# A change to a kernel

A Trainium2 kernel in raw Bass. Each change is traced through the code before it is run; then its result is given, and at the end why.

## The inputs

From the reference program:

~~~python
kernel_name = 'mk_gnn_preln_d2_gnn_r8_bb2b6b'
~~~

The reference program's inputs, by name, type and shape:

~~~text
x: float32 [6250, 128]
src: int32 [200000]
dst: int32 [200000]
edge_attr_64: float32 [200000, 64]
L0_gnn_W1: float32 [128, 64]
L0_gnn_b1: float32 [64]
L0_gnn_W2: float32 [64, 128]
L0_gnn_b2: float32 [128]
L1_gnn_We1: float32 [64, 128]
L1_gnn_be1: float32 [128]
L1_gnn_We2: float32 [128, 128]
L1_gnn_be2: float32 [128]
L1_gnn_Wlin: float32 [128, 128]
L1_gnn_Wn1: float32 [128, 128]
L1_gnn_bn1: float32 [128]
L1_gnn_Wn2: float32 [128, 128]
L1_gnn_bn2: float32 [128]
~~~

## The kernel

This version passes the check below. Parts that the changes do not touch are left out, as marked.

~~~python
import concourse.bass as bass
from concourse import mybir
from contextlib import ExitStack
fp32 = mybir.dt.float32
bf16 = mybir.dt.bfloat16
int32 = mybir.dt.int32
ALU = mybir.AluOpType
ACT = mybir.ActivationFunctionType
AX = mybir.AxisListType
P = 128
N_NODES, N_EDGES = 6250, 200000
F, HID, RBF = 128, 64, 64
NB = -(-N_NODES // P)
LAST_ROWS = N_NODES - (NB - 1) * P
W = 16
NW = NB * P // W
WB = P // W
WC = W * NB
CB = 7
CHUNKS = NB // CB
T = 2
UE = P * T
Q = 4
U = Q * T
GE = P * U
G = -(-N_EDGES // GE)
RING = 4
ITERS = G // RING
HALVES = -(-G // P)
FULL1 = N_EDGES // GE - P
TAIL = N_EDGES - (P + FULL1) * GE
G1 = G - P
UNITS = G * Q
NC = G * U
WP = NW // 4
FAR = 1024
EXACT = 256
PAD_DST = NB * P - 1
PARTS = 3
TW = PARTS * HID
EPS = 1e-5
# ... lines 42 to 44 left out
def gnn_kernel(nc, x, src, dst, edge_attr, W1, b1, W2, b2, We1, be1, We2, be2, Wlin, Wn1, bn1, Wn2, bn2, out):
    ctx = ExitStack()
    with ctx:
        def sb(name, shape, dt):
            return ctx.enter_context(nc.sbuf_tensor(name, shape, dt))
        def sem(name):
            return ctx.enter_context(nc.semaphore(name))
        gcn_table = [nc.dram_tensor(f"gcn_table{i}", (NB * P, TW), bf16, kind="Internal").ap() for i in range(2)]
        adjacency = nc.dram_tensor("adjacency", (NB, P, WB * WC), bf16, kind="Internal").ap()
        lin_table = nc.dram_tensor("lin_table", (NB * P, F), fp32, kind="Internal").ap()
# ... lines 55 to 58 left out
        neg_base = sb("neg_base", [P, NB], fp32)
# ... lines 60 to 88 left out
        ADJ = 2 * WB * WC
        shared1 = sb("shared1", [P, 2 * ADJ // 4], fp32)
        shared2 = sb("shared2", [P, 2 * ADJ // 4], fp32)
        shared3 = sb("shared3", [P, 3 * NC], fp32)
        def part(mem, at, n, dt=fp32):
            v = mem[:, at:at + n]
            return v if dt is fp32 else v.bitcast(dt)
        def halves(v):
            return v.rearrange("p (k e) -> p k e", k=HALVES)
        RAW = HALVES * GE
        raw_d = halves(part(shared1, 0, RAW, int32))
        raw_s = halves(part(shared1, RAW, RAW, int32))
        raw_f = halves(part(shared1, 2 * RAW, RAW))
        dst_i = part(shared1, RAW, NC, int32)
        tmp_i = part(shared1, 0, NC, int32)
        pre = agg
        HOT = 2 * HALVES * Q * WP + UNITS + WC
        adj = [part(m, i * ADJ // 4, ADJ // 4, bf16) for m in (shared1, shared2) for i in range(2)]
        sq = part(shared2, 0, CB * F).rearrange("p (b f) -> p b f", f=F)
        dlo = part(shared2, CB * F, NC // 2, bf16)
        dhi = part(shared2, CB * F + NC // 2, NC // 2, bf16)
        idx_all = sb("idx_all", [P, NC], int32)
        dst_f = sb("dst_f", [P, NC], fp32)
        key = part(shared3, 0, NC)
        src_lo = part(shared3, NC, NC)
        key_b = part(shared3, 2 * NC, NC)
        um_i = sb("um_i", [P, 2, HALVES * Q], int32)
        um_f = sb("um_f", [P, 2, HALVES * Q], fp32)
        um_w = part(pre, 0, 2 * HALVES * Q * WP).rearrange("p (c w) -> p c w", w=WP)
        mm_i = sb("mm_i", [P, 2 * HALVES], int32)
        mm_f = sb("mm_f", [P, 2 * HALVES], fp32)
        unit_i = part(pre, 2 * HALVES * Q * WP, UNITS, int32)
        win_i = sb("win_i", [P, 4], int32)
        win_f = sb("win_f", [P, 4], fp32)
        win_lo = sb("win_lo", [P, 4], fp32)
        win_hi = sb("win_hi", [P, 4], fp32)
        win_t = sb("win_t", [P, 4], fp32)
        windows = sb("windows", [1, 2, NW], int32)
        iota_i = part(pre, HOT + P * U + NB * U, P, int32)
        col_i = part(pre, 2 * HALVES * Q * WP + UNITS, WC, int32)
        col_h = sb("col_h", [P, WC], mybir.dt.float16)
        iota_b = sb("iota_b", [P, P], bf16)
        blk_key = sb("blk_key", [P, NB], fp32)
        tile_lo = sb("tile_lo", [P, T, P], bf16)
        tile_col = sb("tile_col", [P, T, WC], bf16)
        counts = sb("counts", [P, NW], fp32)
        most = sb("most", [P, 1], fp32)
        over_f = sb("over_f", [1, 1], fp32)
        over_i = sb("over_i", [1, 1], int32)
        bounds = sb("bounds", [1, 2 * HALVES * P], int32)
        idx = sb("idx", [P, RING, U], int32)
        gat_w = part(shared2, 0, RING * U * F)
        gat = gat_w.rearrange("p (s u f) -> p s u f", s=RING, u=U)
        gat_b = gat_w.bitcast(bf16).rearrange("p (s c) -> p s c", s=RING)
        ea = part(shared2, RING * U * F, RING * U * RBF).rearrange("p (s c) -> p s c", s=RING)
        hch_in = part(shared2, CB * F, CB * HID).rearrange("p (b c) -> p b c", b=CB)
        hist_lo = part(pre, HOT, P * U, bf16).rearrange("p (s d u) -> p s d u", s=2, u=U)
        hist_hi = part(pre, HOT + P * U, NB * U, bf16).rearrange("p (s d u) -> p s d u", s=2, u=U)
        hot_b = part(shared3, 0, P * U // 2, bf16).rearrange("p (d u) -> p d u", u=U)
        dl_b = sb("dl_b", [P, U], bf16)
        dl_f = sb("dl_f", [P, U], fp32)
        hot_f = part(shared3, 0, U * P).rearrange("p (u d) -> p u d", u=U)
        ea_t = part(shared3, U * P, 4 * P)
        act_t = part(shared3, U * P + 4 * P, 8 * P).rearrange("p (h e) -> p h e", h=2)
        msg = part(shared3, U * P + 12 * P, 8 * F).rearrange("p (h i f) -> p h i f", h=2, i=4)
        c0 = sb("c0", [P, CB, F], fp32)
        c1 = sb("c1", [P, CB, F], fp32)
        hch = sb("hch", [P, CB, F], fp32)
        CHT = 3 * NC - CB * P
        assert CHT >= max(2 * NC, U * P + 12 * P + 8 * F)
        cht = part(shared3, CHT, CB * P).rearrange("p (b q) -> p b q", q=P)
        st = sb("st", [P, 4, CB], fp32)
        pa = ctx.enter_context(nc.psum_tensor("pa", [P, 2, 512], fp32))
        pb = ctx.enter_context(nc.psum_tensor("pb", [P, 2, 512], fp32))
        pc = ctx.enter_context(nc.psum_tensor("pc", [P, 512], fp32))
        pd = ctx.enter_context(nc.psum_tensor("pd", [P, 512], fp32))
        pa_f = pa[:, :, :].rearrange("p a b -> p (a b)")
        pb_f = pb[:, :, :].rearrange("p a b -> p (a b)")
        banks = [pa[:, 0, :], pa[:, 1, :], pb[:, 0, :], pb[:, 1, :]]
        deg_ps = pd[:, 0:NB]
        win_ps = [pa, pb]
# ... lines 170 to 178 left out
        act_done = sem("act_done")
        raw_fp = sem("raw_fp")
        turned = sem("turned")
        turned_out = sem("turned_out")
        mm_ready = sem("mm_ready")
        row_ready = sem("row_ready")
        bounds_ready = sem("bounds_ready")
        um_ready = sem("um_ready")
        um_rows = sem("um_rows")
        win_cols = sem("win_cols")
        win_rows = sem("win_rows")
        windows_ready = sem("windows_ready")
        tile_hot = [sem(f"tile_hot{t}") for t in range(T)]
        tile_used = [sem(f"tile_used{t}") for t in range(T)]
        win_ready = sem("win_ready")
        win_out = sem("win_out")
        adj_stored = [sem(f"adj_stored{i}") for i in range(2)]
        adj_loaded = [sem(f"adj_loaded{i}") for i in range(4)]
        sums_ready = [sem(f"sums_ready{i}") for i in range(2)]
        sums_out = [sem(f"sums_out{i}") for i in range(2)]
        most_ready = sem("most_ready")
        most_row = sem("most_row")
        over_ready = sem("over_ready")
        hist_hot = sem("hist_hot")
        hist_used = sem("hist_used")
        deg_ready = sem("deg_ready")
        class Node:
            def __init__(self, n):
                self.var = sem(f"{n}_var")
                self.std = sem(f"{n}_std")
                self.h = sem(f"{n}_h")
                self.turned = sem(f"{n}_turned")
                self.ht = sem(f"{n}_ht")
                self.mm = sem(f"{n}_mm")
                self.out = sem(f"{n}_out")
                self.stored = sem(f"{n}_stored")
        ln1, lin2, ln2 = Node("ln1"), Node("lin2"), Node("ln2")
# ... lines 216 to 220 left out
            def __init__(self, n):
                self.idx_ready = sem(f"{n}_idx_ready")
                self.gathered = [sem(f"{n}_gathered{s}") for s in range(RING)]
                self.rows_used = sem(f"{n}_rows_used")
                self.hot = sem(f"{n}_hot")
                self.summed = sem(f"{n}_summed")
                self.added = sem(f"{n}_added")
# ... lines 228 to 233 left out
        hid_mm = sem("hid_mm")
        hid_act = sem("hid_act")
        w_mm = sem("w_mm")
        msg_ready = sem("msg_ready")
        passed = sem("passed")
        shared_free = sem("shared_free")
        N_W = 17
        N_POOL = 11
        block = ctx.enter_context(nc.Block())
        def window_spans(eng, regs, b):
            for m in range(2):
                eng.load(regs[m * WB:(m + 1) * WB], windows[0:1, m, bass.ds(b * WB, WB)])
            return [(eng.snap(regs[w], min_val=0, max_val=UNITS - 1), eng.snap(regs[WB + w], min_val=1, max_val=UNITS))
                    for w in range(WB)]
        def first_block(eng, g):
            return eng.value_load(bounds[0:1, bass.ds(g, 1)], min_val=0, max_val=NB - 1)
        def end_block(eng, g):
            return eng.value_load(bounds[0:1, bass.ds(g + HALVES * P, 1)], min_val=1, max_val=NB)
        @block.sync
        def _(sp):
            sp.wait_ge(raw_set, 2)
            for raw, arr in ((raw_d, dst), (raw_s, src)):
                sp.dma_start(raw[:, 0, :], arr[0:P * GE].rearrange("(p e) -> p e", e=GE)).then_inc(raw_loaded, 16)
                sp.dma_start(raw[0:FULL1, 1, :],
                             arr[P * GE:(P + FULL1) * GE].rearrange("(p e) -> p e", e=GE)).then_inc(raw_loaded, 16)
# ... lines 259 to 263 left out
            def row(v, n):
                return v.rearrange("(a n) -> a n", a=1).to_broadcast([n, v.shape[0]])
# ... lines 266 to 272 left out
            for to, of in loads:
                sp.dma_start(to, of).then_inc(w_loaded, 16)
            def store_adj(b, i):
                sp.wait_ge(win_out, (b + 1) * WB + 2)
                sp.dma_start(adjacency[bass.ds(b, 1), :, :].rearrange("a p c -> p (a c)"), adj[i]).then_inc(adj_stored[i], 16)
            store_adj(0, 0)
            with sp.Fori(0, NB // 2) as it:
# ... lines 280 to 284 left out
            def store_table(i):
                sp.wait_ge(split_ready[i], CHUNKS)
                sp.dma_start(gcn_table[i].rearrange("(b p) c -> p b c", p=P), table_sb[:, :, :]).then_inc(table_stored[i], 16)
            with sp.If_ne(over, 0):
                store_table(0)
                store_table(1)
            with sp.Else():
                def load_adj(b, i):
                    sp.dma_start(adj[i], adjacency[bass.ds(b, 1), :, :].rearrange("a p c -> p (a c)")).then_inc(adj_loaded[i], 16)
                sp.wait_ge(adj_stored[0], 16 * (NB // 2 + 1))
                sp.wait_ge(adj_stored[1], 16 * (NB // 2))
# ... lines 296 to 306 left out
            with sp.Fori(0, CHUNKS) as c:
                sp.wait_ge(ln2.out, c + 1)
                sp.dma_start(rows[:, bass.ds(c * CB, CB), :], c1[:, :, :]).then_inc(ln2.stored, 16)
            def load_ea(g, s):
                rows = edge_attr[bass.ds(g * GE, GE), :].rearrange("(q p t) f -> p q (t f)", q=Q, t=T)
                sp.dma_start(ea[:, s, :].rearrange("p (q c) -> p q c", q=Q), rows).then_inc(ea_loaded[s], 16)
# ... lines 313 to 329 left out
            with sp.Fori(0, CHUNKS - 1) as c:
                sp.wait_ge(down.out, c + 1)
                sp.dma_start(out[bass.ds(c * (CB * P), CB * P), :].rearrange("(b p) f -> p b f", p=P),
                             c1[:, :, :]).then_inc(out_stored, 16)
            sp.wait_ge(down.out, CHUNKS)
            sp.dma_start(out[(NB - CB) * P:(NB - 1) * P, :].rearrange("(b p) f -> p b f", p=P),
                         c1[:, 0:CB - 1, :]).then_inc(out_stored, 16)
            sp.dma_start(out[(NB - 1) * P:N_NODES, :], c1[0:LAST_ROWS, CB - 1, :]).then_inc(out_stored, 16)
            sp.wait_ge(out_stored, 16 * (CHUNKS + 1))
        @block.gpsimd
        def _(pool):
            pool.memset(raw_d[:, 1, :], PAD_DST).then_inc(raw_set, 1)
            pool.iota(raw_s[:, 1, :], pattern=[[1, GE]], base=0, channel_multiplier=0).then_inc(raw_set, 1)
            pool.memset(xr[:, NB - 1, :], 0.0).then_inc(raw_set, 1)
            pool.iota(iota_i[:, :], pattern=[[1, P]], base=0, channel_multiplier=0).then_inc(pool_consts, 1)
            pool.iota(base_i[:, :], pattern=[[-P, NB]], base=0, channel_multiplier=0).then_inc(pool_consts, 1)
            pool.memset(ident[:, :], 0.0).then_inc(pool_consts, 1)
            pool.memset(ones3[:, :], 1.0).then_inc(pool_consts, 1)
            pool.memset(zeros_b[:, :], 0.0).then_inc(pool_consts, 1)
            pool.memset(eps_col[:, :], EPS).then_inc(pool_consts, 1)
            pool.iota(col_i[:, :], pattern=[[1, WC]], base=0, channel_multiplier=0).then_inc(pool_consts, 1)
            pool.iota(win_i[:, :], pattern=[[WP, 4]], base=0, channel_multiplier=1).then_inc(pool_consts, 1)
            pool.iota(unit_i[:, 0:Q * P], pattern=[[1, Q], [Q, P]], base=0, channel_multiplier=0).then_inc(pool_consts, 1)
            pool.iota(unit_i[:, Q * P:UNITS], pattern=[[1, Q], [Q, G1]], base=Q * P, channel_multiplier=0).then_inc(pool_consts, 1)
            pool.wait_ge(pool_consts, N_POOL - 1)
            pool.affine_select(out=ident[:, :], in_=ident[:, :], compare_op=ALU.not_equal, fill=1.0, base=0,
                               pattern=[[-1, P]], channel_multiplier=1).then_inc(pool_consts, 1)
            def gather(ps, table, dest, s):
                for j in range(U):
                    pool.indirect_dma_start(
                        out=dest(s, j), out_offset=None, in_=table,
                        in_offset=bass.IndirectOffsetOnAxis(ap=idx[:, s, j:j + 1], axis=0)).then_inc(ps.gathered[s], 16)
            def edge_pass(ps, table, dest):
                for s in range(RING):
                    pool.wait_ge(ps.idx_ready, s + 1)
                    gather(ps, table, dest, s)
                with pool.Fori(1, ITERS) as it:
                    for s in range(RING):
                        pool.wait_ge(ps.idx_ready, it * RING + (s + 1))
                        pool.wait_ge(ps.rows_used, it * RING + (s - RING + 1))
                        pool.sem_inc(passed, 1)
                        gather(ps, table, dest, s)
            pool.wait_ge(over_ready, 1)
            over = pool.alloc_register("over_pool")
            pool.load(over, over_i[0:1, 0:1])
            with pool.If_ne(over, 0):
                for i in range(2):
                    pool.wait_ge(table_stored[i], 16)
                    edge_pass(gcn[i], gcn_table[i], lambda s, j: gat_b[:, s, j * TW:(j + 1) * TW])
            pool.wait_ge(ln2.stored, 16 * CHUNKS)
            edge_pass(lin, lin_table, lambda s, j: gat[:, s, j, :])
        @block.scalar
        def _(act):
            mine = act.alloc_register("act_steps")
            act.reg_mov(mine, 0)
            def step(ins):
                ins.then_inc(act_done, 1)
                act.reg_add(mine, mine, 1)
                act.wait_ge(act_done, mine)
# ... lines 389 to 391 left out
            def transposes_out(nd, c, n):
                act.wait_ge(nd.turned, c + 1)
                act.wait_ge(nd.mm, c)
                act.activation(cht[0:n, :, :], pa_f[0:n, 0:CB * P].rearrange("p (b q) -> p b q", q=P),
                               ACT.Copy).then_inc(nd.ht, 1)
            def std(nd, c):
                act.wait_ge(nd.var, c + 1)
                act.activation(st[:, 2, :], st[:, 1, :], ACT.Sqrt, bias=eps_col[:, :], scale=1.0 / F).then_inc(nd.std, 1)
            act.wait_ge(pool_consts, N_POOL)
            with act.Fori(0, CHUNKS) as c:
                std(ln1, c)
                transposes_out(ln1, c, P)
                act.wait_ge(ln1.mm, c + 1)
                act.activation(tmsg[:, bass.ds(c * CB, CB), :],
                               pb[:, 0, 0:CB * HID].rearrange("p (b q) -> p b q", q=HID), ACT.Copy).then_inc(ln1.out, 1)
            act.wait_ge(deg_ready, 1)
            act.activation(deg_sb[:, :], deg_ps, ACT.Sqrt, bias=1.0).then_inc(deg_ready, 1)
            def next_idx(ps, g, s):
                act.activation(idx[:, s, :], idx_all[:, bass.ds(g * U, U)], ACT.Copy).then_inc(ps.idx_ready, 1)
            def first_idx(ps):
                for s in range(RING):
                    next_idx(ps, s, s)
            def after_gather(ps, it, s):
                act.wait_ge(ps.gathered[s], (it + 1) * (16 * U))
                next_idx(ps, (it + 1) * RING + s, s)
# ... lines 417 to 419 left out
            def sums_copy(i, b, bank):
                act.wait_ge(sums_ready[i], b + 1)
                act.activation(agg_gcn[:, bass.ds(b, 1), :].rearrange("p a c -> p (a c)"), bank[:, 0:TW],
                               ACT.Copy).then_inc(sums_out[i], 1)
            def build_block(b, i, stored, first=False):
                if not first:
                    act.wait_ge(adj_stored[i], stored)
                for w in range(WB):
                    n = b * WB + w
                    act.wait_ge(win_ready, n + 1)
                    act.activation(adj[i][:, w * WC:(w + 1) * WC].rearrange("p (h c) -> p h c", h=2),
                                   win_ps[w % 2][:, :, 0:WC // 2], ACT.Copy,
                                   accum_out=counts[:, bass.ds(n, 1)]).then_inc(win_out, 1)
                    if w == 1 and not first:
                        sums_copy(0, b - 1, sums[1 - i])
            act.wait_ge(shared_free, 1)
            build_block(0, 0, 0, first=True)
            with act.Fori(0, NB // 2) as it:
# ... lines 438 to 443 left out
            def gather_idx(i):
                first_idx(gcn[i])
                with act.Fori(0, ITERS - 1) as it:
                    for s in range(RING):
                        after_gather(gcn[i], it, s)
                for s in range(RING):
                    act.wait_ge(gcn[i].gathered[s], ITERS * 16 * U)
# ... lines 451 to 453 left out
            with act.Else():
                act.wait_ge(split_ready[1], CHUNKS)
                with act.Fori(0, NB // 4) as it:
                    for i in range(4):
# ... lines 458 to 467 left out
            def edge_act(g):
                act.wait_ge(ea_turned, g + 1)
                act.wait_ge(hid_mm, g)
                act.activation(ea_t[:, :], pd[:, :], ACT.Copy).then_inc(ea_out, 1)
                act.wait_ge(hid_mm, g + 1)
                act.wait_ge(w_mm, g)
                act.activation(act_t[:, :, :], pa[:, :, :], ACT.Silu, bias=be1_col[:, :]).then_inc(hid_act, 1)
# ... lines 475 to 489 left out
        def _(dve):
            mine = dve.alloc_register("dve_steps")
            dve.reg_mov(mine, 0)
            def step(ins):
                ins.then_inc(dve_done, 1)
                dve.reg_add(mine, mine, 1)
                dve.wait_ge(dve_done, mine)
            def bc(ap, n):
                return ap.rearrange("p (b a) -> p b a", a=1).to_broadcast([P, ap.shape[1], n])
            def lanes(t, g, n):
                return t[:, bass.ds(g * U, U)].rearrange("p (a u) -> p a u", a=1).to_broadcast([P, n, U])
            dve.wait_ge(pool_consts, N_POOL - 1)
            step(dve.tensor_copy(iota_f[:, :], iota_i[:, :]))
            step(dve.tensor_copy(iota_u[:, :, :], bc(iota_i[:, :], U)))
            step(dve.tensor_copy(neg_base[:, :], base_i[:, :]))
            step(dve.tensor_copy(iota_b[:, :], iota_i[:, :]))
            step(dve.tensor_copy(col_h[:, :], col_i[:, :]))
            step(dve.tensor_scalar(blk_key[:, :], neg_base[:, :], float(NB), None, ALU.mult))
            step(dve.tensor_copy(win_f[:, :], win_i[:, :]))
            dve.wait_ge(raw_loaded, 16 * 6)
            dve.tensor_copy(raw_f[:, :, :], raw_d[:, :, :]).then_inc(raw_fp, 1)
            by_unit = raw_d.rearrange("p k (q e) -> p (k q) e", q=Q)
            for m, op in enumerate((ALU.min, ALU.max)):
                step(dve.tensor_reduce(um_i[:, m, :], by_unit, AX.X, op))
                step(dve.tensor_reduce(mm_i[:, m * HALVES:(m + 1) * HALVES],
                                       um_i[:, m, :].rearrange("p (k q) -> p k q", q=Q), AX.X, op))
            step(dve.tensor_scalar(um_i[:, :, :], um_i[:, :, :], 4, None, ALU.arith_shift_right))
            step(dve.tensor_copy(um_f[:, :, :], um_i[:, :, :]))
            dve.tensor_copy(um_w[:, :, :], bc(um_f[:, :, :].rearrange("p m c -> p (m c)"), WP)).then_inc(um_ready, 1)
            step(dve.tensor_scalar(mm_i[:, :], mm_i[:, :], 7, None, ALU.arith_shift_right))
            step(dve.tensor_copy(mm_f[:, :], mm_i[:, :]))
            dve.tensor_scalar(mm_f[:, HALVES:2 * HALVES], mm_f[:, HALVES:2 * HALVES], 1.0, None, ALU.add).then_inc(mm_ready, 1)
            dve.wait_ge(row_ready, 1)
            dve.tensor_copy(bounds[:, :], row_ps).then_inc(bounds_ready, 1)
            def turned_copy(n, m, to):
                k, r = m // 2, m % 2
                gs = P if k == 0 else G1
                view = to[:, k * GE:k * GE + gs * U].rearrange("p (g j) -> p j g", j=U)[:, 4 * r:4 * r + 4, :]
                dve.wait_ge(turned, n + 1)
                dve.tensor_copy(view, banks[m].rearrange("p (j g) -> p j g", g=P)[:, :, 0:gs]).then_inc(turned_out, 1)
            for m in range(4):
                turned_copy(m, m, dst_f[:, :])
            for m in range(4):
                turned_copy(4 + m, m, idx_all[:, :])
            dve.wait_ge(turned_out, 8)
            step(dve.tensor_copy(dst_i, dst_f[:, :]))
            step(dve.tensor_scalar(tmp_i, dst_i, P - 1, None, ALU.bitwise_and))
            step(dve.tensor_copy(dlo, tmp_i))
            step(dve.tensor_scalar(tmp_i, dst_i, 7, None, ALU.arith_shift_right))
            step(dve.tensor_copy(dhi, tmp_i))
            step(dve.tensor_scalar(tmp_i, idx_all[:, :], P - 1, None, ALU.bitwise_and))
            step(dve.tensor_copy(src_lo, tmp_i))
            step(dve.tensor_scalar(tmp_i, idx_all[:, :], 7, None, ALU.arith_shift_right))
            dve.scalar_tensor_tensor(key, dst_f[:, :], float(NB), tmp_i, ALU.mult, ALU.add).then_inc(shared_free, 1)
            dve.wait_ge(shared_free, 1)
            dve.wait_ge(um_rows, 1)
            some = c0[0:WP, :, :].rearrange("p b f -> p (b f)")[:, 0:UNITS]
            which = c1[0:WP, :, :].rearrange("p b f -> p (b f)")[:, 0:UNITS]
            for i in range(4):
                step(dve.tensor_scalar(some, pa_f[0:WP, 0:UNITS], win_f[0:WP, i:i + 1], None, ALU.is_le))
                step(dve.scalar_tensor_tensor(some, pb_f[0:WP, 0:UNITS], win_f[0:WP, i:i + 1], some, ALU.is_ge, ALU.mult))
                step(dve.scalar_tensor_tensor(which, unit_i[0:WP, :], float(-FAR), some, ALU.add, ALU.mult))
                step(dve.tensor_reduce(win_lo[0:WP, i:i + 1], which, AX.X, ALU.min))
                step(dve.scalar_tensor_tensor(which, unit_i[0:WP, :], 1.0, some, ALU.add, ALU.mult))
                step(dve.tensor_reduce(win_hi[0:WP, i:i + 1], which, AX.X, ALU.max))
            step(dve.tensor_scalar(win_lo[0:WP, :], win_lo[0:WP, :], float(FAR), float(UNITS - 1), ALU.add, ALU.min))
            step(dve.tensor_scalar(win_t[0:WP, :], win_lo[0:WP, :], 1.0, None, ALU.add))
            dve.tensor_tensor(win_hi[0:WP, :], win_hi[0:WP, :], win_t[0:WP, :], ALU.max).then_inc(win_cols, 1)
            dve.wait_ge(win_rows, 1)
            dve.tensor_copy(windows[:, :, :], pa[0:1, :, 0:NW]).then_inc(windows_ready, 1)
            dve.wait_ge(w_loaded, 16 * (N_W - 3))
            dve.wait_ge(pool_consts, N_POOL)
            step(dve.tensor_copy(be2_hi[:, :], be2_rows[:, :]))
            step(dve.tensor_tensor(be2_res[:, :], be2_rows[:, :], be2_hi[:, :], ALU.subtract))
            step(dve.tensor_copy(be2_mid[:, :], be2_res[:, :]))
            step(dve.tensor_tensor(be2_lo[:, :], be2_res[:, :], be2_mid[:, :], ALU.subtract))
            step(dve.tensor_scalar(be2_res[:, :], be2_hi[:, :], ident[0:PARTS, 0:1], None, ALU.mult))
            step(dve.scalar_tensor_tensor(be2_res[:, :], be2_mid[:, :], ident[0:PARTS, 1:2], be2_res[:, :], ALU.mult, ALU.add))
            step(dve.scalar_tensor_tensor(be2_res[:, :], be2_lo[:, :], ident[0:PARTS, 2:3], be2_res[:, :], ALU.mult, ALU.add))
            for i in range(4):
                dve.tensor_copy(be2_parts[:, i, :], be2_res[:, :]).then_inc(consts, 1)
            def layernorm_relu(nd, c, rows):
                step(dve.tensor_reduce(st[:, 0, :], rows, AX.X, ALU.add))
                step(dve.tensor_scalar(st[:, 0, :], st[:, 0, :], -1.0 / F, None, ALU.mult))
                step(dve.tensor_tensor(c0[:, :, :], rows, bc(st[:, 0, :], F), ALU.add))
                step(dve.tensor_tensor(sq, c0[:, :, :], c0[:, :, :], ALU.mult))
                dve.tensor_reduce(st[:, 1, :], sq, AX.X, ALU.add).then_inc(nd.var, 1)
                dve.wait_ge(nd.std, c + 1)
                step(dve.reciprocal(st[:, 3, :], st[:, 2, :]))
                dve.wait_ge(nd.turned, c)
                dve.scalar_tensor_tensor(hch[:, :, :], c0[:, :, :], 0.0, bc(st[:, 3, :], F), ALU.max, ALU.mult).then_inc(nd.h, 1)
                dve.wait_ge(nd.h, c + 1)
            dve.wait_ge(x_loaded, 32)
# ... lines 583 to 595 left out
            def split_out(i, c, tm):
                t = table_sb[:, bass.ds(c * CB, CB), :]
                dve.sem_inc(passed, 1)
                step(dve.tensor_copy(t[:, :, 0:HID], tm))
                dve.sem_inc(passed, 1)
                step(dve.tensor_tensor(c0[:, :, 0:HID], tm, t[:, :, 0:HID], ALU.subtract))
                dve.sem_inc(passed, 1)
                step(dve.tensor_copy(t[:, :, HID:2 * HID], c0[:, :, 0:HID]))
                dve.tensor_tensor(t[:, :, 2 * HID:3 * HID], c0[:, :, 0:HID], t[:, :, HID:2 * HID],
                                  ALU.subtract).then_inc(split_ready[i], 1)
                dve.wait_ge(split_ready[i], c + 1)
            dve.wait_ge(ln1.out, CHUNKS)
            with dve.Fori(0, CHUNKS) as c:
                tm = tmsg[:, bass.ds(c * CB, CB), :]
# ... lines 610 to 613 left out
            def gcn_pass(ps):
                dve.reg_mov(pairs, 0)
                with dve.Fori(0, G) as g:
                    first, end = first_block(dve, g), end_block(dve, g)
                    with dve.Fori(first, end) as b:
                        step(dve.tensor_scalar(dl_b[:, :], dst_f[:, bass.ds(g * U, U)], neg_base[:, bass.ds(b, 1)], None, ALU.add))
                        dve.tensor_tensor(hot_b, iota_u[:, :, :],
                                          dl_b[:, :].rearrange("p (a u) -> p a u", a=1).to_broadcast([P, P, U]),
                                          ALU.is_equal).then_inc(ps.hot, 1)
                        dve.reg_add(pairs, pairs, 1)
                        dve.wait_ge(ps.summed, pairs)
                        a = agg_gcn[:, bass.ds(b, 1), :].rearrange("p a c -> p (a c)")
                        dve.tensor_tensor(a, a, pc[:, 0:TW], ALU.add).then_inc(ps.added, 1)
                    dve.sem_inc(ps.rows_used, 1)
                dve.wait_ge(ps.added, pairs)
                dve.sem_inc(passed, 1)
            units = dve.alloc_register("units_dve")
            dve.reg_mov(units, 0)
            ranges = [dve.alloc_register(f"range_dve{i}") for i in range(2 * WB)]
            dve.wait_ge(windows_ready, 1)
            def build_block(b):
                spans = window_spans(dve, ranges, b)
                step(dve.tensor_scalar(key_b, key, blk_key[:, bass.ds(b, 1)], None, ALU.add))
                dve.sem_inc(passed, 1)
                for w in range(WB):
                    with dve.Fori(*spans[w]) as u:
                        dve.reg_add(units, units, 1)
                        for t in range(T):
                            at = bass.ds(u * T + t, 1)
                            dve.wait_ge(tile_used[t], units)
                            dve.sem_inc(passed, 1)
                            dve.tensor_scalar(tile_lo[:, t, :], iota_b[:, :], src_lo[:, at], None, ALU.is_equal)
                            dve.tensor_scalar(tile_col[:, t, :], col_h[:, :], key_b[:, at], float(-WC * w),
                                              ALU.subtract, ALU.is_equal).then_inc(tile_hot[t], 1)
                dve.wait_ge(tile_hot[T - 1], units)
                dve.sem_inc(passed, 1)
            with dve.Fori(0, NB) as b:
                build_block(b)
            dve.wait_ge(win_out, NW + 2)
            dve.tensor_reduce(most[:, :], counts[:, :], AX.X, ALU.max).then_inc(most_ready, 1)
            dve.wait_ge(most_row, 1)
            step(dve.tensor_reduce(over_f[:, :], pa[0:1, 0, 0:P], AX.X, ALU.max))
            dve.tensor_scalar(over_i[:, :], over_f[:, :], float(EXACT), None, ALU.is_ge).then_inc(over_ready, 1)
            dve.wait_ge(over_ready, 1)
            over = dve.alloc_register("over_dve")
            dve.load(over, over_i[0:1, 0:1])
            dve.wait_ge(sums_out[0], NB + 2)
            with dve.If_ne(over, 0):
                step(dve.memset(agg[:, :], 0.0))
                dve.sem_inc(passed, 1)
                gcn_pass(gcn[0])
                dve.wait_ge(table_stored[0], 16)
            def gcn_sum(c):
                blocks = bass.ds(c * CB, CB)
                a = agg_gcn[:, blocks, :]
                tm = tmsg[:, blocks, :]
                step(dve.tensor_tensor(c0[:, :, 0:HID], a[:, :, 0:HID], a[:, :, HID:2 * HID], ALU.add))
                step(dve.tensor_tensor(c0[:, :, 0:HID], c0[:, :, 0:HID], a[:, :, 2 * HID:3 * HID], ALU.add))
                step(dve.tensor_tensor(c0[:, :, 0:HID], c0[:, :, 0:HID], tm, ALU.add))
                step(dve.tensor_tensor(c0[:, :, 0:HID], c0[:, :, 0:HID], bc(dinv[:, blocks], HID), ALU.mult))
                return tm, a
            def all_rows(ap):
                return ap.rearrange("p (a n) -> p a n", a=1).to_broadcast([P, CB, ap.shape[1]])
# ... lines 677 to 688 left out
            with dve.Fori(0, CHUNKS) as c:
                rows = xr[:, bass.ds(c * CB, CB), :]
                tm, a = gcn_sum(c)
                dve.wait_ge(lin2.turned, c)
                dve.tensor_copy(hch_in[:, :, :], c0[:, :, 0:HID]).then_inc(lin2.h, 1)
                step(dve.tensor_tensor(rows, rows, all_rows(b2_all[:, :]), ALU.add))
                dve.wait_ge(lin2.mm, c + 1)
# ... lines 696 to 703 left out
            def lin_group(g, it, s):
# ... lines 705 to 708 left out
                for h in range(2):
                    dve.tensor_tensor(msg[:, h, :, :], pb[:, h, :].rearrange("p (i f) -> p i f", f=F),
                                      rows[:, h, :, :], ALU.mult).then_inc(msg_ready, 1)
                dve.wait_ge(msg_ready, g * 2 + 2)
                dve.sem_inc(lin.rows_used, 1)
                with dve.Fori(first, end) as b:
                    step(dve.tensor_scalar(dl_f[:, :], dst_f[:, bass.ds(g * U, U)], neg_base[:, bass.ds(b, 1)], None, ALU.add))
                    dve.tensor_tensor(hot_f[:, :, :], iota_f[:, :].rearrange("p (a d) -> p a d", a=1).to_broadcast([P, U, P]),
                                      bc(dl_f[:, :], P), ALU.is_equal).then_inc(lin.hot, 1)
                    dve.reg_add(pairs, pairs, 1)
                    dve.wait_ge(lin.summed, pairs)
                    a = agg_lin[:, bass.ds(b, 1), :].rearrange("p a c -> p (a c)")
                    dve.tensor_tensor(a, a, pc[:, 0:F], ALU.add).then_inc(lin.added, 1)
            with dve.Fori(0, ITERS) as it:
                for s in range(RING):
# ... lines 724 to 726 left out
            with dve.Fori(0, CHUNKS) as c:
                blocks = bass.ds(c * CB, CB)
                dve.wait_ge(up.turned, c)
                dve.sem_inc(passed, 1)
                dve.tensor_copy(c0[:, :, :], agg_lin[:, blocks, :]).then_inc(up.h, 1)
                dve.wait_ge(down.mm, c + 1)
                dve.wait_ge(out_stored, c * 16)
                dve.tensor_tensor(c1[:, :, :], xr[:, blocks, :], pa_f[:, 0:CB * F].rearrange("p (b q) -> p b q", q=F),
                                  ALU.add).then_inc(down.out, 1)
        @block.tensor
        def _(pe):
# ... lines 738 to 773 left out
            def turn(nd, c, rows, n):
                pe.wait_ge(nd.h, c + 1)
                pe.wait_ge(nd.ht, c)
                pe.sem_inc(passed, 1)
                for j in range(CB):
                    last = pe.transpose(pa_f[0:n, j * P:(j + 1) * P], rows(j), ident[:, :])
                last.then_inc(nd.turned, 1)
            pe.wait_ge(w_loaded, 16 * (N_W - 3))
            pe.wait_ge(windows_ready, 1)
            with pe.Fori(0, CHUNKS) as c:
                turn(ln1, c, lambda j: hch[:, j, :], P)
                pe.wait_ge(ln1.ht, c + 1)
                pe.wait_ge(ln1.out, c)
                for j in range(CB):
                    last = pe.matmul(pb[:, 0, j * HID:(j + 1) * HID], cht[:, j, :], w1_sb[:, :], start=True, stop=True)
                last.then_inc(ln1.mm, 1)
            pe.matmul(deg_ps, zeros_b[:, :], zeros_b[:, 0:NB], start=True, stop=False).then_inc(hist_used, 1)
            with pe.Fori(0, ITERS * RING // 2) as it:
                for s in range(2):
# ... lines 793 to 795 left out
                    last.then_inc(hist_used, 1)
            pe.matmul(deg_ps, zeros_b[:, :], zeros_b[:, 0:NB], start=False, stop=True).then_inc(deg_ready, 1)
            units = pe.alloc_register("units_pe")
            pe.reg_mov(units, 0)
            ranges = [pe.alloc_register(f"range_pe{i}") for i in range(2 * WB)]
            for t in range(T):
                pe.sem_inc(tile_used[t], 1)
            def edge_sum(ps, first):
                for h in range(2):
                    last = pe.matmul(ps[:, h, 511:512], zeros_b[:, :], zeros_b[:, 0:1], start=first, stop=not first)
                return last
            def convolve(i, b, block, bank):
                pe.wait_ge(sums_out[i], b + 1)
                pe.sem_inc(passed, 1)
                by_source = block.rearrange("p (d h) -> p h d", h=NB)
                for h in range(NB):
                    last = pe.matmul(bank[:, 0:TW], by_source[:, h, :], table_sb[:, h, :], start=(h == 0), stop=(h == NB - 1))
                return last.then_inc(sums_ready[i], 1)
            def build_block(b, i, first=False):
                spans = window_spans(pe, ranges, b)
                for w in range(WB):
                    ps = win_ps[w % 2]
                    pe.wait_ge(win_out, b * WB + w + 1)
                    pe.sem_inc(passed, 1)
                    edge_sum(ps, True)
                    with pe.Fori(*spans[w]) as u:
                        pe.reg_add(units, units, 1)
                        for t in range(T):
                            pe.wait_ge(tile_hot[t], units)
                            for h in range(2):
                                last = pe.matmul(ps[:, h, 0:WC // 2], tile_lo[:, t, :],
                                                 tile_col[:, t, h * WC // 2:(h + 1) * WC // 2], start=False, stop=False)
                            last.then_inc(tile_used[t], 1)
                    edge_sum(ps, False).then_inc(win_ready, 1)
                    if w == 0 and not first:
                        pe.wait_ge(win_out, b * WB + 2)
                        convolve(0, b - 1, adj[1 - i], sums[1 - i])
            pe.wait_ge(ln1.out, CHUNKS)
            pe.wait_ge(deg_ready, 2)
            build_block(0, 0, first=True)
            pe.wait_ge(split_ready[0], CHUNKS)
            with pe.Fori(0, NB // 2) as it:
                build_block(it * 2 + 1, 1)
                build_block(it * 2 + 2, 0)
            pe.wait_ge(win_out, NW + 2)
            convolve(0, NB - 1, adj[0], sums[0])
# ... lines 842 to 867 left out
            with pe.Else():
                pe.wait_ge(split_ready[1], CHUNKS)
                with pe.Fori(0, NB // 4) as it:
                    for i in range(4):
# ... lines 872 to 889 left out
            def turn_ea(g, it, s, parts=1):
                pe.wait_ge(ea_loaded[s], (it + 1) * 16 + (16 if parts == 2 else 0))
                pe.wait_ge(ea_out, g)
                for i in range(4):
                    last = pe.transpose(pd[:, i * P:(i + 1) * P], ea[:, s, i * P:(i + 1) * P], ident[:, :])
                last.then_inc(ea_turned, 1)
            def layer1(g):
                pe.wait_ge(ea_out, g + 1)
                pe.wait_ge(hid_act, g)
                for h in range(2):
                    half = slice(h * RBF, (h + 1) * RBF)
                    last = pe.matmul(pa[:, h, :], we1_sb[half, :], ea_t[half, :], start=True, stop=True)
                last.then_inc(hid_mm, 1)
            def layer2(g):
                pe.wait_ge(hid_act, g + 1)
                pe.wait_ge(msg_ready, g * 2)
                for h in range(2):
                    pe.matmul(pb[:, h, :], ones3[:, :], be2_parts[:, :, :].rearrange("p i f -> p (i f)"),
                              start=True, stop=False)
                    for i in range(4):
                        last = pe.matmul(pb[:, h, i * F:(i + 1) * F], act_t[:, h, i * P:(i + 1) * P], we2_sb[:, :],
                                         start=False, stop=(i == 3))
                last.then_inc(w_mm, 1)
            def lin_group(g, it, s, more=True, parts=1):
                first, end = first_block(pe, g), end_block(pe, g)
                if more:
# ... lines 916 to 939 left out
            with pe.Fori(0, CHUNKS) as c:
# ... lines 941 to 944 left out
                pe.matmul(pb_f[:, 0:512], wn1_sb[:, :], rows[:, 0:512], start=True, stop=True)
                pe.matmul(pb_f[:, 512:CB * P], wn1_sb[:, :], rows[:, 512:CB * P], start=True, stop=True).then_inc(up.mm, 1)
                pe.wait_ge(up.out, c + 1)
                for j in range(CB):
                    last = pe.matmul(pa_f[:, j * F:(j + 1) * F], hch[:, j, :], wn2_sb[:, :], start=True, stop=True)
                last.then_inc(down.mm, 1)
_INS = ['x', 'src', 'dst', 'edge_attr_64', 'L0_gnn_W1', 'L0_gnn_b1', 'L0_gnn_W2', 'L0_gnn_b2', 'L1_gnn_We1', 'L1_gnn_be1',
        'L1_gnn_We2', 'L1_gnn_be2', 'L1_gnn_Wlin', 'L1_gnn_Wn1', 'L1_gnn_bn1', 'L1_gnn_Wn2', 'L1_gnn_bn2']
def kernel(**inputs):
# ... lines 954 to 959 left out
    for name in _INS:
        a = _np.ascontiguousarray(inputs[name])
        arrays[f"in_{name}_dram"] = a
        args.append(nc.dram_tensor(f"in_{name}_dram", a.shape, _mybir.dt.from_np(a.dtype), kind="ExternalInput").ap())
    args.append(nc.dram_tensor("out_dram", (N_NODES, F), _mybir.dt.float32, kind="ExternalOutput").ap())
# ... lines 965 to 968 left out
~~~

## The check

Each version is built for the chip and then run in the instruction-level simulator with its race detector on. The run must end, and the outputs must be finite and agree with the reference within bounds. A version can fail by a data race, a semaphore race, a deadlock, NaN or inf, wrong values, a read of memory that it has not written, or a refusal by the build. The simulator fills memory that was never written with NaN and refuses most reads of bytes that still belong to an earlier tile.

## Change 1, to the kernel above

~~~diff
--- before.py
+++ after.py
@@ -109,9 +109,8 @@
         dhi = part(shared2, CB * F + NC // 2, NC // 2, bf16)
         idx_all = sb("idx_all", [P, NC], int32)
         dst_f = sb("dst_f", [P, NC], fp32)
-        key = part(shared3, 0, NC)
-        src_lo = part(shared3, NC, NC)
-        key_b = part(shared3, 2 * NC, NC)
+        keys = [part(shared3, 0, NC), part(shared3, 2 * NC, NC)]
+        src_lo = part(shared3, NC, NC // 2, bf16)
         um_i = sb("um_i", [P, 2, HALVES * Q], int32)
         um_f = sb("um_f", [P, 2, HALVES * Q], fp32)
         um_w = part(pre, 0, 2 * HALVES * Q * WP).rearrange("p (c w) -> p c w", w=WP)
@@ -127,10 +126,9 @@
         iota_i = part(pre, HOT + P * U + NB * U, P, int32)
         col_i = part(pre, 2 * HALVES * Q * WP + UNITS, WC, int32)
         col_h = sb("col_h", [P, WC], mybir.dt.float16)
-        iota_b = sb("iota_b", [P, P], bf16)
-        blk_key = sb("blk_key", [P, NB], fp32)
-        tile_lo = sb("tile_lo", [P, T, P], bf16)
-        tile_col = sb("tile_col", [P, T, WC], bf16)
+        iota_t = sb("iota_t", [P, P, T], bf16)
+        loop_lo = sb("loop_lo", [P, P, T], bf16)
+        loop_col = sb("loop_col", [P, T, WC], bf16)
         counts = sb("counts", [P, NW], fp32)
         most = sb("most", [P, 1], fp32)
         over_f = sb("over_f", [1, 1], fp32)
@@ -154,6 +152,8 @@
         c0 = sb("c0", [P, CB, F], fp32)
         c1 = sb("c1", [P, CB, F], fp32)
         hch = sb("hch", [P, CB, F], fp32)
+        head_col = c0[:, :, :].rearrange("p b f -> p (b f)")[:, 0:T * WC // 2].bitcast(bf16).rearrange("p (t c) -> p t c", t=T)
+        head_lo = c1[:, 0, :].bitcast(bf16).rearrange("p (d t) -> p d t", t=T)
         CHT = 3 * NC - CB * P
         assert CHT >= max(2 * NC, U * P + 12 * P + 8 * F)
         cht = part(shared3, CHT, CB * P).rearrange("p (b q) -> p b q", q=P)
@@ -188,6 +188,10 @@
         win_cols = sem("win_cols")
         win_rows = sem("win_rows")
         windows_ready = sem("windows_ready")
+        key_ready = [sem(f"key_ready{i}") for i in range(2)]
+        key_used = [sem(f"key_used{i}") for i in range(2)]
+        head_hot = sem("head_hot")
+        head_used = sem("head_used")
         tile_hot = [sem(f"tile_hot{t}") for t in range(T)]
         tile_used = [sem(f"tile_used{t}") for t in range(T)]
         win_ready = sem("win_ready")
@@ -243,7 +247,7 @@
         def window_spans(eng, regs, b):
             for m in range(2):
                 eng.load(regs[m * WB:(m + 1) * WB], windows[0:1, m, bass.ds(b * WB, WB)])
-            return [(eng.snap(regs[w], min_val=0, max_val=UNITS - 1), eng.snap(regs[WB + w], min_val=1, max_val=UNITS))
+            return [(eng.snap(regs[w], min_val=1, max_val=UNITS - 1), eng.snap(regs[WB + w], min_val=2, max_val=UNITS))
                     for w in range(WB)]
         def first_block(eng, g):
             return eng.value_load(bounds[0:1, bass.ds(g, 1)], min_val=0, max_val=NB - 1)
@@ -369,6 +373,15 @@
                         pool.wait_ge(ps.rows_used, it * RING + (s - RING + 1))
                         pool.sem_inc(passed, 1)
                         gather(ps, table, dest, s)
+            pool.wait_ge(shared_free, 1)
+            pool.wait_ge(ln1.out, CHUNKS)
+            pool.tensor_scalar(keys[1], keys[0], float(-P * NB), None, ALU.add).then_inc(key_ready[1], 1)
+            pool.wait_ge(key_ready[1], 1)
+            with pool.Fori(0, NB // 2) as it:
+                for i in range(2):
+                    pool.wait_ge(key_used[i], it + 1)
+                    pool.sem_inc(passed, 1)
+                    pool.tensor_scalar(keys[i], keys[i], float(-2 * P * NB), None, ALU.add).then_inc(key_ready[i], 1)
             pool.wait_ge(over_ready, 1)
             over = pool.alloc_register("over_pool")
             pool.load(over, over_i[0:1, 0:1])
@@ -501,10 +514,9 @@
             dve.wait_ge(pool_consts, N_POOL - 1)
             step(dve.tensor_copy(iota_f[:, :], iota_i[:, :]))
             step(dve.tensor_copy(iota_u[:, :, :], bc(iota_i[:, :], U)))
+            step(dve.tensor_copy(iota_t[:, :, :], bc(iota_i[:, :], T)))
             step(dve.tensor_copy(neg_base[:, :], base_i[:, :]))
-            step(dve.tensor_copy(iota_b[:, :], iota_i[:, :]))
             step(dve.tensor_copy(col_h[:, :], col_i[:, :]))
-            step(dve.tensor_scalar(blk_key[:, :], neg_base[:, :], float(NB), None, ALU.mult))
             step(dve.tensor_copy(win_f[:, :], win_i[:, :]))
             dve.wait_ge(raw_loaded, 16 * 6)
             dve.tensor_copy(raw_f[:, :, :], raw_d[:, :, :]).then_inc(raw_fp, 1)
@@ -540,7 +552,8 @@
             step(dve.tensor_scalar(tmp_i, idx_all[:, :], P - 1, None, ALU.bitwise_and))
             step(dve.tensor_copy(src_lo, tmp_i))
             step(dve.tensor_scalar(tmp_i, idx_all[:, :], 7, None, ALU.arith_shift_right))
-            dve.scalar_tensor_tensor(key, dst_f[:, :], float(NB), tmp_i, ALU.mult, ALU.add).then_inc(shared_free, 1)
+            dve.scalar_tensor_tensor(keys[0], dst_f[:, :], float(NB), tmp_i, ALU.mult, ALU.add).then_inc(shared_free, 1)
+            dve.sem_inc(key_ready[0], 1)
             dve.wait_ge(shared_free, 1)
             dve.wait_ge(um_rows, 1)
             some = c0[0:WP, :, :].rearrange("p b f -> p (b f)")[:, 0:UNITS]
@@ -552,7 +565,7 @@
                 step(dve.tensor_reduce(win_lo[0:WP, i:i + 1], which, AX.X, ALU.min))
                 step(dve.scalar_tensor_tensor(which, unit_i[0:WP, :], 1.0, some, ALU.add, ALU.mult))
                 step(dve.tensor_reduce(win_hi[0:WP, i:i + 1], which, AX.X, ALU.max))
-            step(dve.tensor_scalar(win_lo[0:WP, :], win_lo[0:WP, :], float(FAR), float(UNITS - 1), ALU.add, ALU.min))
+            step(dve.tensor_scalar(win_lo[0:WP, :], win_lo[0:WP, :], float(FAR + 1), float(UNITS - 1), ALU.add, ALU.min))
             step(dve.tensor_scalar(win_t[0:WP, :], win_lo[0:WP, :], 1.0, None, ALU.add))
             dve.tensor_tensor(win_hi[0:WP, :], win_hi[0:WP, :], win_t[0:WP, :], ALU.max).then_inc(win_cols, 1)
             dve.wait_ge(win_rows, 1)
@@ -631,24 +644,37 @@
             dve.reg_mov(units, 0)
             ranges = [dve.alloc_register(f"range_dve{i}") for i in range(2 * WB)]
             dve.wait_ge(windows_ready, 1)
-            def build_block(b):
+            def columns(to, i, tile, w):
+                return dve.tensor_scalar(to, col_h[:, :], keys[i][:, bass.ds(tile, 1)], float(-WC * w), ALU.subtract, ALU.is_equal)
+            def sources(to, tile):
+                return dve.tensor_tensor(to[:, :, :], iota_t[:, :, :],
+                                         src_lo[:, bass.ds(tile, T)].rearrange("p (a t) -> p a t", a=1).to_broadcast([P, P, T]),
+                                         ALU.is_equal)
+            def build_block(b, i, k, first=False):
                 spans = window_spans(dve, ranges, b)
-                step(dve.tensor_scalar(key_b, key, blk_key[:, bass.ds(b, 1)], None, ALU.add))
+                dve.wait_ge(key_ready[i], k + 1)
                 dve.sem_inc(passed, 1)
                 for w in range(WB):
-                    with dve.Fori(*spans[w]) as u:
+                    second, end = spans[w]
+                    head = second * T - T
+                    dve.wait_ge(head_used, b * WB + w)
+                    sources(head_lo, head)
+                    columns(head_col[:, 0, :], i, head, w)
+                    columns(head_col[:, 1, :], i, head + 1, w).then_inc(head_hot, 1)
+                    if w == 0 and not first:
+                        dve.wait_ge(tile_hot[T - 1], units)
+                        dve.sem_inc(key_used[1 - i], 1)
+                    with dve.Fori(second, end) as u:
                         dve.reg_add(units, units, 1)
-                        for t in range(T):
-                            at = bass.ds(u * T + t, 1)
-                            dve.wait_ge(tile_used[t], units)
-                            dve.sem_inc(passed, 1)
-                            dve.tensor_scalar(tile_lo[:, t, :], iota_b[:, :], src_lo[:, at], None, ALU.is_equal)
-                            dve.tensor_scalar(tile_col[:, t, :], col_h[:, :], key_b[:, at], float(-WC * w),
-                                              ALU.subtract, ALU.is_equal).then_inc(tile_hot[t], 1)
-                dve.wait_ge(tile_hot[T - 1], units)
-                dve.sem_inc(passed, 1)
-            with dve.Fori(0, NB) as b:
-                build_block(b)
+                        dve.wait_ge(tile_used[0], units)
+                        columns(loop_col[:, 0, :], i, u * T, w)
+                        dve.wait_ge(tile_used[1], units)
+                        sources(loop_lo, u * T).then_inc(tile_hot[0], 1)
+                        columns(loop_col[:, 1, :], i, u * T + 1, w).then_inc(tile_hot[1], 1)
+            build_block(0, 0, 0, first=True)
+            with dve.Fori(0, NB // 2) as it:
+                build_block(it * 2 + 1, 1, it)
+                build_block(it * 2 + 2, 0, it + 1)
             dve.wait_ge(win_out, NW + 2)
             dve.tensor_reduce(most[:, :], counts[:, :], AX.X, ALU.max).then_inc(most_ready, 1)
             dve.wait_ge(most_row, 1)
@@ -811,6 +837,11 @@
                 for h in range(NB):
                     last = pe.matmul(bank[:, 0:TW], by_source[:, h, :], table_sb[:, h, :], start=(h == 0), stop=(h == NB - 1))
                 return last.then_inc(sums_ready[i], 1)
+            def tile_counts(ps, lo, col, t):
+                for h in range(2):
+                    last = pe.matmul(ps[:, h, 0:WC // 2], lo[:, :, t], col[:, t, h * WC // 2:(h + 1) * WC // 2],
+                                     start=False, stop=False)
+                return last
             def build_block(b, i, first=False):
                 spans = window_spans(pe, ranges, b)
                 for w in range(WB):
@@ -818,14 +849,16 @@
                     pe.wait_ge(win_out, b * WB + w + 1)
                     pe.sem_inc(passed, 1)
                     edge_sum(ps, True)
+                    pe.wait_ge(head_hot, b * WB + w + 1)
+                    pe.sem_inc(passed, 1)
+                    for t in range(T):
+                        last = tile_counts(ps, head_lo, head_col, t)
+                    last.then_inc(head_used, 1)
                     with pe.Fori(*spans[w]) as u:
                         pe.reg_add(units, units, 1)
                         for t in range(T):
                             pe.wait_ge(tile_hot[t], units)
-                            for h in range(2):
-                                last = pe.matmul(ps[:, h, 0:WC // 2], tile_lo[:, t, :],
-                                                 tile_col[:, t, h * WC // 2:(h + 1) * WC // 2], start=False, stop=False)
-                            last.then_inc(tile_used[t], 1)
+                            tile_counts(ps, loop_lo, loop_col, t).then_inc(tile_used[t], 1)
                     edge_sum(ps, False).then_inc(win_ready, 1)
                     if w == 0 and not first:
                         pe.wait_ge(win_out, b * WB + 2)
~~~

### Trace

1. The hunks in order.
- `key`/`key_b` become `keys[0]` (words 0..1567 of `shared3`) and `keys[1]` (3136..4703). `src_lo` becomes bf16 in words 1568..2351.
- `iota_b`, `blk_key`, `tile_lo`, `tile_col` go; `iota_t`, `loop_lo`, `loop_col` come.
- `head_col` is laid over `c0`, `head_lo` over `c1`.
- Semaphores `key_ready[2]`, `key_used[2]`, `head_hot`, `head_used` are added.
- `window_spans` bounds move up by one, and `win_lo` uses `FAR + 1`.
- GpSimd gains a key loop before `over_ready`.
- VectorE writes `iota_t` and `keys[0]`, raises `key_ready[0]`, and gets a new `build_block`.
- TensorE runs a head unit per window through `tile_counts`.

2. Constants: NB=49, NW=392, WB=8, WC=784, T=2, UNITS=784, NC=1568, P*NB=6272. `shared3` has 4704 words, so `keys[1]` fits exactly. SBUF growth: removed 256+196+512+3136 bytes, added 512+512+3136, net +60 bytes per partition. No sum is needed.

3. Are the overlays the right size? `head_col` takes 784 fp32 words of the 896 in `c0`, giving 1568 bf16 = 2*784. `head_lo` takes 128 words, giving 256 bf16 = 128*2. Both fit.

4. Do the spans still cover every unit? With first unit L and last H, `win_lo` = min(L+1, 783) and the end is max(H+1, win_lo+1). L=0,H=3: head is unit 0, loop 1..3. L=H=5: head 5, loop covers only 6, whose one-hots match nothing in the window. L=783: head 782, loop 783. An empty window gives 783 and 784. The head index runs 0..1564, so `bass.ds(tile, T)` ends at 1566; the loop ends at 1568. All are in bounds, and each unit is counted once.

5. Are the key values right? The old form subtracted b*128*49; the new one has `keys[1]` = key-6272, and each buffer then drops by 12544. Block 2 on `keys[0]` sees key-12544. Magnitudes stay under 2^24, so fp32 is exact. `src_lo` reaches 127, exact in bf16, and `col_h` is as before. GpSimd touches SBUF only, as the Trainium skill requires of that engine.

6. Can the loop tiles be overwritten early? On trip n VectorE waits `tile_used[0]` >= n, writes `loop_col[:,0]`, waits `tile_used[1]` >= n, then writes all of `loop_lo`. TensorE's initial increments make trip 1 free; trip 2 requires both trip-1 uses. `tile_hot[0]` rises with `sources`, after column 0 on VectorE's strict FIFO; `tile_hot[1]` follows column 1. These pair correctly.

7. And the head? Window n waits `head_used` >= n, which TensorE raises after both tiles of window n-1, then writes and raises `head_hot`; TensorE waits n+1. Window 0 needs 0, window 391 needs 391. `c0` comes from `split_out`, whose last reader is closed by `dve.wait_ge(split_ready[i], c + 1)`. Afterwards `dve.wait_ge(win_out, NW + 2)` puts every head matmul before reuse. What lines 583 to 595 do with `c1`, if anything, is left out; the printed earlier user, `which`, is stepped.

8. The stationary operand `lo[:, :, t]` has a step of 2 elements within the partition and dim 0 remains the partition; that is a legal pattern. Matmuls use start=False after `edge_sum(ps, True)` has cleared both banks, as before.

9. Key handshake counts. Blocks 1,3..47 raise `key_used[0]` 24 times; blocks 2,4..48 raise `key_used[1]` 24 times. The GpSimd loop of 24 trips waits 1..24 on each. No wait is unmet. `key_ready[0]` is raised once by VectorE and 24 times by GpSimd, reaching 25; VectorE waits 1 for block 0 and up to 25 for block 48. VectorE's bare `sem_inc` may precede its write landing, but `dve.wait_ge(shared_free, 1)` closes that. GpSimd's first raise follows `key_used[0]`, itself after block 0's wait, so the two increment sources do not mix.

10. `key_ready[1]` is raised 1+24=25 times by GpSimd. VectorE waits `k + 1` with k=it, so at most 24, at block 47. Who waits for the 25th? At it=23, i=1, GpSimd waits `key_used[1]` >= 24, which block 48 raises at w=0, then rewrites all of `keys[1]`. That value would serve a block 49, which does not exist. No printed line waits for 25.

11. Does the start stay safe? `keys[1]` covers words 3136..4703 and `cht` starts at CHT=4704-896=3808, so they overlap on 3808..4703. At the start GpSimd waits `pool.wait_ge(ln1.out, CHUNKS)`, which follows every ln1 matmul reading `cht`. The first write is ordered.

12. Does the last write precede the next `cht` write? ScalarE writes `cht` in `transposes_out`, whose waits are `nd.turned` and `nd.mm`. These trace back through TensorE and VectorE to `over_ready`, `win_out`, `sums_out` and `adj_loaded`. None comes from GpSimd after the last key update. VectorE's final GpSimd-derived knowledge is `key_ready[0]` = 25, raised by the instruction before the last `keys[1]` update.

13. Could GpSimd's next work close it? It waits `over_ready`, which orders VectorE before GpSimd, not the reverse. With over=0 it skips the gathers and waits `pool.wait_ge(ln2.stored, 16 * CHUNKS)`; its next raises are in the lin gathers, after ln2 is complete. `passed` is raised without waits in the printed code. The calls of `transposes_out` for lin2 and ln2 are in left-out lines, but the nodes have `ht` semaphores and TensorE's `turn` waits `nd.ht`. Their `cht` write therefore stands before any new GpSimd signal.

14. Is time enough? The convolutions lie between, so the values would come out right on an ordinary schedule. The Trainium skill says engines run in parallel and synchronize only through semaphores; elapsed time is no order.

15. Weighing: spans, arithmetic, the head and loop handshakes and the counts hold. An open place is the last GpSimd rewrite of `keys[1]` against ScalarE's later `cht` write. The forecast is a data race on `shared3` words 3808..4703; the chance left for a pass rests on an ordering in unprinted lines.

Verdict before the run: it fails with a data race (chance of passing: 27 in 100).

### Result

The version failed with a data race.

~~~text
RaceCondition: Single-core race (core 0)
WRITE(shared3) without proper synchronization with prior op WRITE(shared3) which is Pool instruction #68, but this WRITE is only synchronized with Pool instructions through #67.
Prior Instruction I-318 :  PL TensorScalarPtr out=[dt.float32@shared3_set+3136:[[4704, 128], [1, 1568]]] in=[dt.float32@shared3_set+3136:[[4704, 128], [1, 1568]], -12544] op0=AluOpType.add reverse0=False op1=AluOpType.bypass reverse1=False apply_transpose=False is_tensor_scalar_addr=False is_scalar_tensor_tensor=False is_tensor_tensor_scan=False negate_second_output=False  update:S[key_ready1]++1
Current Instruction I-1430 : ACT Activation wait:S[lin2_mm]>=R[Activation_Activation___fori_1421_i_snap_1424] out=[dt.float32@shared3_set+3808:[[4704, 64], [1, 896]]] in=[dt.float32@pa_set:[[1024, 64], [1, 896]], 0, 1, 0] func=ActivationFunctionType.Copy  update:S[lin2_ht]++1
~~~

## Trying a fix

Step 12 found this: Pool instruction I-318, the `keys[1]` update from word 3136, is ordered only through #67 when I-1430 writes `cht` from 3808. VectorE must take the 25th `key_ready[1]` count before its later signals; block 48 already takes the last `keys[0]` count.

~~~diff
--- before.py
+++ after.py
@@ -676,4 +676,5 @@
                 build_block(it * 2 + 1, 1, it)
                 build_block(it * 2 + 2, 0, it + 1)
+            dve.wait_ge(key_ready[1], NB // 2 + 1)
             dve.wait_ge(win_out, NW + 2)
             dve.tensor_reduce(most[:, :], counts[:, :], AX.X, ALU.max).then_inc(most_ready, 1)
~~~

GpSimd raises `key_ready[1]` 1 + 24 = 25 times, and its last raise needs only `key_used[1]` at 24, given in block 48 before the new wait, so no cycle arises. VectorE's later `lin2.h` reaches ScalarE through `lin2.turned`, ordering I-1430; the later `msg` writes are VectorE's own and follow the new wait. No memory is added. The remaining risk is a second fault in the later phases, which the first run did not complete, or an effect of left-out lines. Chance of passing: 88 in 100.

The patched version passed the check.

The run confirms the added wait on `key_ready[1]`; it was not run on a chip. The patch cures the fault, giving up only overlap between VectorE's later work and an update that no block reads. Leaving out that update would be another place to mend. "needs only `key_used[1]` at 24" is too narrow: GpSimd first passes `key_used[0]` at 24, raised in block 47. The lin2 call of `turn` is in left-out lines.

## Why change 1 failed

The deciding rule, from the Trainium skill's overview page, is that engines run in parallel and synchronize only through semaphores. Before the change VectorE wrote `key_b` itself inside `step`, which waits for completion, so its later signals carried that order. A chip lacks the order too; a late update would corrupt `cht`. Much work lies between, so whether it would strike is not run.

The trace in hindsight. The forecast was right, and by the real cause; steps 10 to 12 decided it. Step 1 is loose on `window_spans`: the two `min_val` bounds move up by one, and the `max_val` bounds stay. The counts recompute: net growth 60 bytes, 24 raises on each `key_used`, 25 on each `key_ready`, the largest `head` index 1564.

Steps 12 and 13 rested partly on left-out lin2 lines; the message settles that the lin2 `cht` write is the unordered one. Step 7 left `c1` open at left-out lines; the patched version, which adds just the wait, settles that under the check. Its pass also bears out step 5's values, while step 14's claim about the values without the wait is not run.

To carry over. When a producer moves to another engine with a ready/used handshake over shared memory, count its last unconsumed write as well, and look for an order from it to the next owner's access to those bytes: a wait on its signal or on a later one that covers it, taken by that owner or passed on through other engines.
